# A change to a kernel

A Trainium2 kernel in raw Bass. Each change is traced through the code before it is run; then its result is given, and at the end why.

## The inputs

From the reference program:

~~~python
kernel_name = 'mk_gnn_resnorm_d2_gnn_r8_73b5a0'
~~~

The reference program's inputs, by name, type and shape:

~~~text
x: float32 [12500, 128]
src: int32 [200000]
dst: int32 [200000]
L0_gnn_W_heads: float32 [8, 128, 64]
L0_gnn_a_heads: float32 [8, 128]
L0_gnn_gamma_h: float32 [8, 64]
L0_gnn_beta_h: float32 [8, 64]
L0_gnn_W_out: float32 [512, 128]
L0_gnn_a_out: float32 [256]
L0_gnn_gamma_o: float32 [128]
L0_gnn_beta_o: float32 [128]
L0_gnn_W_res: float32 [128, 128]
L0_gnn_b_res: float32 [128]
L1_gnn_Wl0: float32 [128, 128]
L1_gnn_Wr0: float32 [128, 128]
L1_gnn_b0: float32 [128]
L1_gnn_g0: float32 [128]
L1_gnn_be0: float32 [128]
L1_gnn_rm0: float32 [128]
L1_gnn_rv0: float32 [128]
L1_gnn_Wl1: float32 [128, 128]
L1_gnn_Wr1: float32 [128, 128]
L1_gnn_b1: float32 [128]
L1_gnn_g1: float32 [128]
L1_gnn_be1: float32 [128]
L1_gnn_rm1: float32 [128]
L1_gnn_rv1: float32 [128]
~~~

## The kernel

This version passes the check below. Parts that the changes do not touch are left out, as marked.

~~~python
from contextlib import ExitStack
import numpy as np
import concourse.bass as bass
from concourse import mybir
F32 = mybir.dt.float32
I32 = mybir.dt.int32
I16 = mybir.dt.int16
BF16 = mybir.dt.bfloat16
ALU = mybir.AluOpType
ACT = mybir.ActivationFunctionType
AX = mybir.AxisListType.X
ds = bass.ds
N = 12500
E = 200000
D = 128
H = 8
DH = 64
NP_ = 125
NT = N // NP_
TC = 4
CH = TC * NP_
NC = N // CH
EP = 128
TH = 8
PAIRS = TH // 2
SB = -(-E // (2 * TH * EP))
ET = SB * 2 * TH
RING = 4
TRIPS = 2 * SB // RING
NOWHERE = 2 * N
NPAIR = ET // 2
WIN = 22
NS = 5
SN = N // NS
NV = NS + 1
WHOLE = NS
SW = SN + WIN
NW = N + WIN
HP = H // 2
NFC = SN // CH
FB = 4
KB = 64
# ... lines 43 to 49 left out
NEVER = 50000.0
ROUND = 12582912.0
# ... lines 52 to 57 stand in the diff
ROW0 = D + H
ROW1 = D + 1
# ... lines 60 to 64 left out
BIG = 1e30
class Links:
    def __init__(self, eng, sem, base=0):
        self.eng, self.sem, self.base, self.k = eng, sem, base, 0
    def __call__(self, ins):
        self.k += 1
        ins.then_inc(self.sem, 1)
        self.eng.wait_ge(self.sem, self.base + self.k)
# ... lines 73 to 79 left out
def by_pairs(eng, first, lagged, second):
    def round_(e, chunks, before):
        for u in chunks[:1]:
            first(e, u)
        for u in before:
            lagged(e - 2, u)
        for u in chunks[1:]:
            first(e, u)
        for u in chunks:
            second(e, u)
# ... lines 90 to 95 left out
def by_four(eng, *stages):
    with eng.Fori(0, NC // 4) as i:
        for first in (0, 2):
            for stage in stages:
                for u in (first, first + 1):
                    stage(i * 4, u)
    for first in range(0, NC % 4, 2):
        for stage in stages:
            for u in range(first, min(first + 2, NC % 4)):
                stage(NC // 4 * 4, u)
def by_four_from_table(eng, in_table, *stages):
    for lo, hi, table in ((0, in_table, True), (in_table, NC // 4, False)):
# ... lines 108 to 112 left out
    for first in range(0, NC % 4, 2):
# ... lines 114 to 116 left out
def by_lagged_pairs(eng, in_table, round_):
    def four(e, lead, first_old, second_old):
        round_(e, (0, 1), (-2, -1) if lead else (), first_old)
        round_(e, (2, 3), (0, 1), second_old)
    four(0, False, True, True)
    with eng.Fori(1, in_table) as i:
        four(i * 4, True, True, True)
    four(in_table * 4, True, True, False)
    with eng.Fori(in_table + 1, NC // 4) as i:
        four(i * 4, True, False, False)
    last = range(NC % 4)
    round_(NC // 4 * 4, last, (-2, -1), False)
    round_(NC // 4 * 4, (), last, False)
def gnn_kernel(nc, x, src_t, dst_t, dst, W_heads, a_heads, gamma_h, beta_h, W_out, a_out, gamma_o, beta_o,
               W_res, b_res, Wl0, Wr0, b0, g0, be0, rm0, rv0, Wl1, Wr1, b1, g1, be1, rm1, rv1, out):
    ctx = ExitStack()
    with ctx:
# ... lines 134 to 137 left out
        def part(buf, p, at, *dims):
            n = int(np.prod(dims))
            names = "abc"[:len(dims)]
            v = buf[0:p, at:at + n]
            if len(dims) == 1:
                return v
            return v.rearrange(f"p ({' '.join(names)}) -> p {' '.join(names)}", **dict(zip(names, dims)))
        def sem(name):
            return ctx.enter_context(nc.semaphore(name))
        def dram(name, shape, dt=F32):
            return nc.dram_tensor(name, shape, dt).ap()
        t_gat0 = dram("t_gat0", (N, ROW0))
# ... lines 150 to 153 left out
        edges_d = dram("edges_d", (EP, ET, COLS), BF16)
# ... lines 155 to 157 left out
        win0_d = dram("win0_d", (NW, 3 * K0), BF16)
        win1_d = dram("win1_d", (NW, 3 * K1), BF16)
        bnd0_d = dram("bnd0_d", (NP_, NT * H))
# ... lines 161 to 164 left out
        acc = sb("acc", [128, H * SW])
# ... lines 166 to 168 left out
        dstf = sb("dstf", [EP, ET], I16)
# ... lines 170 to 174 left out
        rows_all = sb("rows", [EP, RING * TH * ROW0])
# ... lines 176 to 188 left out
        smax = sb("smax", [EP, TH, H])
        wgt = sb("wgt", [EP, 2, TH, H])
        rhs = sb("rhs", [EP, 2, TH, H * WIN])
        s1col = sb("s1col", [EP, 1])
        roff = sb("roff", [EP, 1])
        ident = sb("ident", [128, 128])
        identb = sb("identb", [128, 128], BF16)
        iota_w = sb("iota_w", [EP, WIN])
        ones = sb("ones", [128, CH])
# ... lines 198 to 202 left out
        w_sb = acc[:, 14400:14400 + H * DH].rearrange("p (h j) -> p h j", h=H)
        wz = sb("wz", [128, H, DH])
        a_bc = acc[:, 16384:16384 + 2 * H * DH].rearrange("p (h j) -> p h j", h=H)
        wa = sb("wa", [128, 2 * H])
        prod = acc[:, 0:HP * D]
# ... lines 208 to 223 left out
        stg = sb("stg", [128, FB, CH])
        vrow = sb("vrow", [128, 2, 5, D])
        col1 = sb("col1", [128, 2 * H])
        amax = sb("amax", [128, H])
        a8 = sb("a8", [H, 1])
        t8 = sb("t8", [H, H])
        nsc = part(acc, NP_, 0, NT, 2 * H)
        nwin = part(acc, NP_, 2048, NT, K0)
        nlr = part(acc, NP_, 4096, NT, H)
        nres = part(acc, NP_, 5120, NT, K0)
        nw3 = acc[0:NP_, 7168:7168 + NT * 3 * K0 // 2].bitcast(BF16).rearrange("p (t k) -> p t k", t=NT)
# ... lines 235 to 243 left out
        NCAND = 4 * NS + NV
        cand = sb("cand", [SB, NCAND])
        ccol = sb("ccol", [NCAND, 1])
        lh = sb("lh", [1, NCAND])
        limits = sb("limits", [1, 2 * NS + NV])
        trips = sb("trips", [1, 2, NS])
        xt = part(acc, NP_, 12544, 4, TC, D)
        ht = part(acc, NP_, 12544 + 4 * TC * D, 4, TC, D)
        zt = part(acc, NP_, 12544 + 4 * TC * D, 4, TC, D)
        rowb = part(acc, NP_, 12544 + 4 * TC * D, 2, TC, ROW0)
        xT = part(acc, 128, 17664, 2, CH)
# ... lines 255 to 257 left out
        bnode, dnode, rest = (part(acc, NP_, at, NT * H) for at in (13600, 18488, 15700))
# ... lines 259 to 275 left out
        srci = acc[0:EP, 18400:18400 + ET].bitcast(I32)
        src_q, dst_q = (acc[0:EP, 8192 + i * ET:8192 + (i + 1) * ET] for i in range(2))
        edges_b = den[0:EP, 5000:5000 + COLS * ET // 2].bitcast(BF16).rearrange("p (t k) -> p t k", k=COLS)
        keys_at = 5000 + COLS * ET // 2
        edge_keys = den[0:EP, keys_at:keys_at + (NC + 1 + ET) // 2].bitcast(I16)
        same_key = den[0:EP, 10600:10600 + ET // 2].bitcast(BF16)
        earlier = den[0:EP, 11400:11400 + ET // 2].bitcast(BF16)
        tile_max = part(acc, SB, 7424, 2 * TH)
        tile_lt = part(acc, SB, 10240, NT, 2 * TH)
        tile_n = part(acc, SB, 7460, NT)
# ... lines 286 to 344 left out
                  .bitcast(BF16).rearrange("p (g s) -> p g s", g=GP) for u in range(2)]
        h_src = [rows_all[0:NP_, u * (EP * GP // 2):(u + 1) * (EP * GP // 2)].bitcast(BF16) for u in range(2)]
# ... lines 347 to 352 stand in the diff
        lnst = sb("lnst", [NP_, 2, TC, 6])
        lnmv = sb("lnmv", [NP_, 2, TC, 2])
        lnr = sb("lnr", [NP_, 2, TC])
        lnb = sb("lnb", [NP_, 2, TC])
        psa = psb("psa", [128, 4, 512])
        psc = psb("psc", [128, 4, 512])
        p_oht = psc[:, 0, :].bitcast(BF16).rearrange("p (t n) -> p t n", t=TH)
# ... lines 360 to 365 stand in the diff
        cst_l = sem("cst_l")
        alone = sem("alone")
        phase = sem("phase")
        sp_in = sem("sp_in")
        sp_out = sem("sp_out")
        dve_l = sem("dve_l")
# ... lines 372 to 381 stand in the diff
        bn_ready = sem("bn_ready")
        bias_ps = sem("bias_ps")
        idx_in = [sem(f"idx_in{i}") for i in range(RING)]
        rows_in = {p: [sem(f"rows_in_{p}{i}") for i in range(n)] for p, n in (("g0", RING), ("g1", RING), ("s0", 2), ("s1", 2))}
        adw_in = [sem(f"adw_in{i}") for i in range(2)]
        ohb_ready = sem("ohb_ready")
        oh_ready = sem("oh_ready")
# ... lines 389 to 403 left out
        den_clear = sem("den_clear")
        rng_done = sem("rng_done")
        def phase_sems(name, plain, primed=()):
            S = {k: sem(f"{name}_{k}") for k in tuple(plain) + tuple(primed)}
            S["primed"] = [S[k] for k in primed]
            return S
        n_x = phase_sems("n_x", ("in0", "in1", "in2", "in3", "xps", "row", "out0", "out1"), ("xsb", "mps", "msb", "stored"))
        n_bn = phase_sems("n_bn", ("in0", "in1", "bc"), ("row", "stat"))
        n_msg = phase_sems("n_msg", ("in0", "in1", "bc", "out0", "out1", "scored", "own"), ("nrm", "mps", "zt", "tps", "row", "stored"))
        den_sems = phase_sems("n_d", ("cp", "dif", "ex", "parts", "rs"), ("ps", "dn", "tps", "rt"))
        n_den = [dict(den_sems, turn=k + 1, base=k * NC) for k in range(2)]
        norm_plain = ("in0", "in1", "in2", "in3", "xps", "acp", "row", "out0", "out1",
                      "var", "std", "own_b")
        n_fin = phase_sems("n_f0", norm_plain, ("xsb", "mps", "msb", "stored"))
# ... lines 418 to 420 left out
        lst = phase_sems("ls", ("in", "read", "oh", "lt", "lts", "nps", "lt2", "pos", "ohp", "rhs", "sc", "ev", "tp", "ix", "out"))
        hyb = phase_sems("h", ("ohs", "ohd", "gps", "ev", "seg", "comb", "var", "std", "norm", "own"),
                         ("turn", "at", "ht", "mps", "used"))
        h_in = {k: [sem(f"h_{k}_in{u}") for u in range(2)] for k in ("lists", "idx", "own", "rows")}
        h_out = [sem(f"h_out{u}") for u in range(2)]
        act_l = sem("act_l")
# ... lines 427 to 435 stand in the diff
                longest = eng.value_load(of, min_val=1, max_val=N + WIN)
                with eng.Fori(0, longest, WIN) as w0:
# ... lines 438 to 474 left out
        def value(eng, reg, most=MAX_HALVES):
# ... lines 476 to 507 left out
        def rows_of(table, c):
            return table[ds(c * CH, CH), :].rearrange("(t p) w -> p t w", p=NP_)
# ... lines 510 to 541 left out
        def pool_step(eng, layer):
            n0 = NT * layer
            def gathers(e, k):
                u = k % 2
                eng.wait_ge(h_in["idx"][u], (e + n0) * 8 + 16 * (k // 2 + 1))
                if later(e, k):
                    eng.wait_ge(hyb["seg"], e + (n0 + k - 1))
                    eng.sem_inc(alone, 1)
# ... lines 550 to 557 left out
        def pool_store(eng, S, primed, src, table, width):
            def store(e, u):
                eng.wait_ge(S["row"], e + (u + 1 + primed))
                eng.dma_start(rows_of(table, e + u), src[:, u % 2, :, 0:width]).then_inc(S[f"out{u % 2}"], 16)
            def stored(e, u):
# ... lines 563 to 568 stand in the diff
                eng.wait_ge(S["row"], e + (u + 1))
                eng.dma_start(rows_of(t_sage0, e + u), zt[:, u % 4, :, :]).then_inc(S[f"out{u % 2}"], 16)
                eng.dma_start(rows_of(t_parts[0][AHEAD:, :], e + u), fin_parts(e, u, table)).then_inc(S[f"out{u % 2}"], 16)
            def stored(e, u, table):
                eng.wait_ge(S[f"out{u % 2}"], e * 16 + 32 * (u // 2 + 1))
                eng.sem_inc(S["stored"], 1)
            by_four_from_table(eng, KB // (4 * TC), store, stored)
        @block.gpsimd
        def _(eng):
# ... lines 578 to 581 left out
            eng.memset(ones[:, :], 1.0).then_inc(cst, 1)
# ... lines 583 to 622 left out
            for S in (n_x, n_bn, n_msg, den_sems, n_fin, hyb):
# ... lines 624 to 637 stand in the diff
            phase_end(eng, 4)
            pool_store(eng, dict(n_msg, row=n_msg["scored"]), 0, rowb, t_gat1, ROW1)
# ... lines 640 to 651 left out
        def sp_pass(eng, spec, regs, bases, lists=None):
# ... lines 653 to 686 left out
            def run(s0, v, lo, hi, w0):
                def front(b, slot, first):
# ... lines 689 to 694 left out
                    for q in range(PAIRS):
# ... lines 696 to 698 left out
                        eng.dma_start(adw[:, half, q, 0:3 * k], spec["window"][ds(at + s0, WIN), :]).then_inc(adw_in[half], 16)
                def main(b, slot, next_front):
# ... lines 701 to 710 left out
                    load_idx(slot, eng.snap(nxt[1], min_val=0, max_val=(2 * SB - spec["slots"]) // spec["unit"]))
# ... lines 712 to 717 stand in the diff
                    eng.dma_start(y1_d[p, :, ds(s * SN + ck * CH, CH)], stg[:, u, :]).then_inc(fl_out[u], 16)
# ... lines 719 to 721 left out
            eng.reg_add(ni, ni, 1)
# ... lines 723 to 728 stand in the diff
            for slot in range(spec["slots"]):
                eng.wait_ge(idx_in[slot], value(eng, ni) * 16)
            eng.sem_inc(alone, 1)
        def sp_step(eng, layer):
# ... lines 733 to 746 left out
            def own(e, k):
                u = k % 2
                if later(e, k):
                    eng.wait_ge(hyb["used"], e + (n0 + k + 1))
                eng.dma_start(h_h[u], node_rows((t_sage0, t_sage1)[layer], e + k)).then_inc(h_in["own"][u], 16)
                if layer:
                    eng.dma_start(h_x[u], node_rows(t_sage0, e + k)).then_inc(h_in["own"][u], 16)
# ... lines 754 to 759 left out
        def sp_node(eng, S, first, second=None):
            def load(e, u):
                eng.wait_ge(S["msb"], e + (u + 1))
                eng.dma_start(xt[:, u, :, :], rows_of(first, e + u)).then_inc(S[f"in{u}"], 16)
                if second is not None:
                    eng.dma_start(ht[:, u, :, :], rows_of(second, e + u)).then_inc(S[f"in{u}"], 16)
            by_four(eng, load)
# ... lines 767 to 769 left out
        def _(eng):
# ... lines 771 to 776 left out
            n_in, n_out = [0], [0]
# ... lines 778 to 780 left out
            def store(dst_, src_):
                eng.dma_start(dst_, src_).then_inc(sp_out, 16)
                n_out[0] += 1
            def store_windows(table, k):
                store(table[0:N, :].rearrange("(t p) c -> p t c", p=NP_), nw3[:, :, 0:3 * k])
                store(table[N:NW, :], nw3[0:WIN, 0, 0:3 * k])
# ... lines 787 to 793 left out
            load(go[:, :], gamma_o.rearrange("(p o) -> p o", o=1))
# ... lines 795 to 819 stand in the diff
            load(bnode[:, :], bnd0_d)
            load(ao_bc, a_out.rearrange("(o r j) -> o r j", o=1, r=2).to_broadcast([NP_, 2, D]))
            def load_chunk(e, u):
                eng.wait_ge(n_bn["stat"], e + (u + 1))
                eng.dma_start(y1[:, u, :, :], chunk(y1_d, (e + u) * CH)).then_inc(n_bn[f"in{u}"], 16)
# ... lines 825 to 827 left out
            def load_again(e, u):
                eng.wait_ge(n_msg["mps"], e + (u + 1))
                eng.dma_start(y1[:, u, :, :], chunk(y1_d, (e + u) * CH)).then_inc(n_msg[f"in{u}"], 16)
            by_chunk(eng, load_again)
            eng.wait_ge(win_ready, 2)
# ... lines 833 to 851 left out
            for layer, spec in enumerate((S0, S1)):
                for k in range(0, KB, KB // 4) if layer else ():
                    rows_k = t_parts[layer][AHEAD + k * NP_:AHEAD + (k + KB // 4) * NP_, :]
                    load(table1[:, k:k + KB // 4, :], rows_k.rearrange("(k p) n -> p k n", p=NP_))
                sp_pass(eng, spec, regs, bases)
                eng.wait_ge(sp_in, 16 * n_in[0])
# ... lines 858 to 864 stand in the diff
        def act_lists(eng, regs):
# ... lines 866 to 868 left out
            def squares(first):
# ... lines 870 to 872 left out
                if first:
                    eng.wait_ge(lst["pos"], n)
                    eng.wait_ge(lst["sc"], n)
# ... lines 876 to 908 left out
        def act_pass(eng, spec, nf, nm, nxt, lists=None):
# ... lines 910 to 912 left out
            def front(b, slot, first):
                half = slot % 2
                f = count(eng, nf, MAX_HALVES)
                if h == 1:
                    eng.wait_ge(oh_ready, f)
                    eng.activation(ohb[:, half, :, :], oh[:, half, :, :], ACT.Copy).then_inc(ohb_ready, 1)
                eng.wait_ge(oht_ps, f)
                eng.activation(oht[:, :, :], p_oht[0:WIN, :, 0:EP], ACT.Copy).then_inc(oht_sb, 1)
            def main(b, slot, next_front):
# ... lines 922 to 929 left out
                if lists and half == 1:
                    counted(value(eng, lists[0], MAX_BLOCKS))
# ... lines 932 to 937 stand in the diff
                    eng.wait_ge(fl_free, s * NCHUNK + (i + 1))
                    eng.activation(stg[:, u, :], psa[:, u, 0:CH], ACT.Copy).then_inc(fl_sb, 1)
# ... lines 940 to 972 left out
        def act_node(eng, S):
# ... lines 974 to 983 left out
            def round_(e, now, old, table):
                for u in now:
                    copies(e, u)
                for u in old:
                    deviation(e, u)
# ... lines 989 to 1027 left out
        def _(eng):
# ... lines 1029 to 1032 left out
            eng.wait_ge(cst, 12)
            eng.activation(identb[:, :], ident[:, :], ACT.Copy)
# ... lines 1035 to 1048 stand in the diff
            act_den(eng, n_den[0], H)
            act_reciprocals(eng, n_den[0], H)
# ... lines 1051 to 1053 left out
            def add_bias(e, u):
                eng.wait_ge(S["mps"], e + (u + 3))
                eng.wait_ge(S["tps"], e + (u + 1))
                eng.activation(mT[u], psa[0:D, u, 0:CH], ACT.Identity, bias=bcol[:, 0:1]).then_inc(S["zt"], 1)
            def copy_rows(e, u):
                eng.wait_ge(S["tps"], e + (u + 3))
                eng.wait_ge(S["stored"], e + (u + 1))
                eng.activation(rowb[:, u, :, 0:D], psa[0:NP_, 2 + u, 0:TC * D].rearrange("p (t n) -> p t n", t=TC),
                               ACT.Copy).then_inc(S["row"], 1)
# ... lines 1063 to 1081 left out
        def pe_pass(eng, spec, regs, lists=None):
# ... lines 1083 to 1192 left out
        def pe_step(eng, layer):
# ... lines 1194 to 1237 left out
            def step(e, t):
# ... lines 1239 to 1246 left out
                        products(e, t - 2)
                for g in range(GP, GT) if there(e, t - 1) else ():
# ... lines 1249 to 1258 stand in the diff
                eng.wait_ge(S["cp"], e + (S["base"] + u + 1))
                eng.sem_inc(alone, 1)
# ... lines 1261 to 1275 left out
        def pe_transpose(eng, S, tile, loads):
            def stage(e, u):
                eng.wait_ge(S[f"in{u}"], e * (4 * loads) + 16 * loads)
                eng.wait_ge(S["xsb"], e + (u + 1))
                for t in range(TC):
                    last = eng.transpose(psc[:, u % 2, t * NP_:(t + 1) * NP_], tile[:, u, t, :], ident[0:NP_, 0:NP_])
                last.then_inc(S["xps"], 1)
            return stage
        def pe_node(eng, S, tile, loads, weights):
# ... lines 1285 to 1295 left out
            def round_(e, now, old, table):
                for u in now:
                    turn(e, u)
                for u in old:
                    turn_back(e, u)
                for u in now:
                    products(e, u)
            by_lagged_pairs(eng, KB // (4 * TC), round_)
        @block.tensor
        def _(eng):
            regs = [eng.alloc_register(f"{n}_pe") for n in ("nb", "nf", "nm", "nk", "nxt")]
            lists = eng.alloc_register("lists_pe")
            nwins.extend(eng.alloc_register(f"nwin{i}_pe") for i in range(2))
# ... lines 1309 to 1330 stand in the diff
            pe_pass(eng, G0, regs)
            phase_end(eng, 3)
# ... lines 1333 to 1340 left out
            def spread_heads(e, u):
                eng.wait_ge(n_bn["row"], e + (u + 1))
                spread_chunk((psa, psc)[u], e, u).then_inc(n_bn["bc"], 1)
            by_chunk(eng, spread_heads)
            eng.wait_ge(bn_ready, 1)
            for p in range(HP):
                last = eng.matmul(p_den[0:D, 0:1], woa[:, p, :], shf[:, p:p + 1], start=(p == 0), stop=(p == HP - 1))
            last.then_inc(bias_ps, 1)
            phase_end(eng, 4)
            S = n_msg
            def spread_again(e, u):
                eng.wait_ge(S["nrm"], e + (u + 2))
                spread_chunk(psc, e, u).then_inc(S["bc"], 1)
            def messages(e, u):
# ... lines 1355 to 1358 left out
                last.then_inc(S["mps"], 1)
            def turn_messages(e, u):
                eng.wait_ge(S["zt"], e + (u + 3))
                eng.wait_ge(S["row"], e + (u + 1))
# ... lines 1363 to 1390 left out
        def dve_pass(eng, spec, regs, bases, lists=None):
# ... lines 1392 to 1720 left out
        def _(eng):
# ... lines 1722 to 1725 left out
                eng.reg_mov(r, 0)
# ... lines 1727 to 1739 stand in the diff
                link(eng.tensor_copy(nwin[:, :, 0:h], sc))
                link(eng.tensor_copy(bnode[:, 0:NT * h].rearrange("p (t h) -> p t h", h=h), nwin[:, :, h:2 * h]))
# ... lines 1742 to 1751 stand in the diff
                if k:
                    eng.wait_ge(den_clear, k)
                    eng.sem_inc(alone, 1)
# ... lines 1755 to 1760 stand in the diff
            link(eng.tensor_reduce(gmax[:, :], by_pair, axis=AX, op=ALU.max))
# ... lines 1762 to 1770 left out
            eng.sem_inc(tables, 1)
# ... lines 1772 to 1778 left out
            for s in range(NS):
                link(ts(tch[:, 0, :], bmn[:, 1, :], float(s * SN), None, ALU.is_ge))
                link(ts(tch[:, 1, :], bmn[:, 0, :], float((s + 1) * SN), None, ALU.is_lt))
                link(tt(tch[:, 2, :], tch[:, 0, :], tch[:, 1, :], ALU.mult))
# ... lines 1783 to 1796 stand in the diff
            link(ts(lo, lo, -1.0, float(2 * SB), ALU.mult, ALU.add))
            link(ts(lo, lo, float(2 * SB - 1), None, ALU.min))
# ... lines 1799 to 1805 left out
            link(eng.scalar_tensor_tensor(hi, n_trips, float(RING), lo, ALU.mult, ALU.add))
# ... lines 1807 to 1856 stand in the diff
            def denominators(S, h):
# ... lines 1858 to 1862 left out
                eng.wait_ge(S["dn"], S["base"] + NC + 2)
                eng.sem_inc(alone, 1)
# ... lines 1865 to 1883 left out
                eng.sem_inc(S["parts"], 1)
# ... lines 1885 to 1905 left out
            def batch_norm(n, gamma, beta, k):
# ... lines 1907 to 1911 left out
                link(tt(shf[:, 0:n], beta, shf[:, 0:n], ALU.subtract))
            batch_norm(HP, gh[:, :], bh[:, :], 1)
            for p in range(HP):
                link(ts(wob[:, p, :], woa[:, p, :], scl[:, p:p + 1], None, ALU.mult))
            eng.sem_inc(bn_ready, 1)
            eng.wait_ge(bias_ps, 1)
            link(eng.tensor_copy(bcol[:, :], p_den[0:D, 0:1]))
            phase_end(eng, 4)
            S = n_msg
            def normalise_again(e, u):
# ... lines 1922 to 1924 left out
                tt(yv, yv, psc[:, :, 0:CH], ALU.mult).then_inc(S["nrm"], 1)
            def row_scores(e, u):
                own = Links(eng, S["own"], (e + u) * 5)
                eng.wait_ge(S["row"], e + (u + 3))
                z = rowb[:, u, :, 0:D]
                for r in range(2):
                    last = tt(a_prod[r], z, ao_bc[:, r, :].unsqueeze(1).to_broadcast([NP_, TC, D]), ALU.mult)
                    if r == 0:
                        last.then_inc(S["own"], 1)
                        own.k += 1
                own(last)
                for r in range(2):
                    last = eng.tensor_reduce(nsc[:, ds((e + u) * TC, TC), r], a_prod[r], axis=AX, op=ALU.add)
                    if r == 0:
                        last.then_inc(S["own"], 1)
                        own.k += 1
                own(last)
                own(ts(rowb[:, u, :, D], nsc[:, ds((e + u) * TC, TC), 0], 1.0, None, ALU.mult))
# ... lines 1943 to 1949 stand in the diff
            link(eng.memset(s1col[:, :], float(N)))
            link(eng.memset(roff[:, :], 0.0))
# ... lines 1952 to 1961 left out
            dve_max(1, smax[:, :, 0:1], 4, EP)
            denominators(n_den[1], 2)
            both = dnode[:, 0:2 * NT].rearrange("p (t h) -> p t h", h=2)
            link(eng.tensor_copy(dn1, both[:, :, 0]))
            eng.wait_ge(row_ps, 4)
            link(ts(broken[:, 0:1], psc[:, 3, 0:1], float(E), None, ALU.is_equal))
            link(ts(broken[:, 1:2], psc[:, 3, 1:2], 0.0, None, ALU.is_equal))
            link(tt(broken[:, 0:1], broken[:, 0:1], broken[:, 1:2], ALU.mult))
            link(ts(roff1[:, :], broken[:, 0:1], NEVER, None, ALU.mult))
# ... lines 1971 to 1979 left out
            def normalise(e, u):
                S = n_bn
                eng.wait_ge(S["bc"], e + (NC + u + 1))
# ... lines 1983 to 1995 left out
            def layer_norm(S):
# ... lines 1997 to 2002 left out
                def centre(e, u):
                    own = Links(eng, S["own_a"], (e + u) * 4 + NC * 5)
# ... lines 2005 to 2008 left out
                    eng.sem_inc(S["msb"], 1)
# ... lines 2010 to 2018 left out
                def scale(e, u, table):
                    own = Links(eng, S["own_b"], (e + u) * 8)
# ... lines 2021 to 2035 left out
                    eng.sem_inc(S["row"], 1)
                def round_(e, now, old, table):
                    for u in now:
                        residual(e, u)
                    for u in old:
                        centre(e, u)
                    for u in old:
                        scale(e, u, table)
# ... lines 2044 to 2063 left out
def kernel(x, src, dst, **weights):
# ... lines 2065 to 2070 left out
    src, dst = whole_blocks(src, 0), whole_blocks(dst, NOWHERE)
# ... lines 2072 to 2092 left out
~~~

## The check

Each version is built for the chip and then run in the instruction-level simulator with its race detector on. The run must end, and the outputs must be finite and agree with the reference within bounds. A version can fail by a data race, a semaphore race, a deadlock, NaN or inf, wrong values, a read of memory that it has not written, or a refusal by the build. The simulator fills memory that was never written with NaN and refuses most reads of bytes that still belong to an earlier tile.

## Change 1, to the kernel above

~~~diff
--- before.py
+++ after.py
@@ -52,6 +52,7 @@
 MID = -(EP - 1) / 2
 COLS = 6
 AHEAD = NP_ + 1
+WT = 22
 LV = 2 * GT + TP
 K0 = 2 * H + 1
 K1 = 3
@@ -347,6 +348,12 @@
         ao_bc = rhs[0:NP_, 0, 0:2, 0:D]
         a_prod = [rhs[0:NP_, 1, r * TC:(r + 1) * TC, 0:D] for r in range(2)]
         mT = [stg[:, u, :] for u in range(2)]
+        x_rows = part(rows_all, NP_, 0, 4, TC, D)
+        x_rowb = part(rows_all, NP_, 4 * TC * D, 4, TC, ROW0)
+        x_turned = [stg[:, u, :] for u in range(4)]
+        nw3_first = nw3[:, 0:WT, 0:3 * K0]
+        nw3_others = stg[:, :, :].rearrange("p b n -> p (b n)").bitcast(BF16)[0:NP_, 0:(NT - WT) * 3 * K0].rearrange(
+            "p (t k) -> p t k", k=3 * K0)
         oh_dst1 = rows_all[:, 2 * TH * ROW0:2 * TH * ROW0 + (GT * NP_ + 1) // 2].bitcast(BF16)[:, 0:GT * NP_].rearrange("p (g n) -> p g n", g=GT)
         oh_dst = [stg[:, :, :].rearrange("p b n -> p (b n)").bitcast(BF16)[:, 0:GT * NP_].rearrange("p (g n) -> p g n", g=GT),
                   oh_dst1]
@@ -360,6 +367,7 @@
         p_turn = [psc[:, u, :].bitcast(BF16).rearrange("p (t n) -> p t n", t=2 * TC) for u in range(2)]
         p_src_t = psa[0:GP, 3, 128:192].bitcast(BF16)
         p_adx = psc[:, 1, :]
+        p_limits = psa[:, 2, :]
         p_den = psc[:, 2, :]
         p_dens = (psc[:, 2, :], psc[:, 3, :])
         cst = sem("cst")
@@ -372,10 +380,10 @@
         col_sb = sem("col_sb")
         row_ps = sem("row_ps")
         tables = sem("tables")
-        mx_part = sem("mx_part")
-        mx_t = sem("mx_t")
-        mx_diag = sem("mx_diag")
-        mx_bc = sem("mx_bc")
+        edges_out = sem("edges_out")
+        win_out = sem("win_out")
+        mx_sb = sem("mx_sb")
+        mx_ps = sem("mx_ps")
         win_ready = sem("win_ready")
         sqrt_arg = sem("sqrt_arg")
         sqrt_done = sem("sqrt_done")
@@ -427,9 +435,11 @@
         dup_l = sem("dup_l")
         block = ctx.enter_context(nc.Block())
         ENGINES = 5
+        LOADS_1 = 16 * 11
+        WINDOWS_STORED = 7
         def phase_end(eng, k):
             eng.drain().then_inc(phase, 1)
-            eng.wait_ge(phase, ENGINES * k)
+            eng.wait_ge(phase, ENGINES * (k - 1))
         def node_ranges(eng, spec, run, after=None):
             def rounds(s0, v, lo, hi):
                 of = gen_i[0:1, 0:1] if spec.get("rest") else lohi[0:1, ds(v + 2 * NS, 1)]
@@ -563,6 +573,20 @@
                 eng.wait_ge(S[f"out{u % 2}"], e * 8 + 16 * (u // 2 + 1))
                 eng.sem_inc(S["stored"], 1)
             by_four(eng, store, stored)
+        def pool_x_rows(eng):
+            S = n_x
+            def store(e, u):
+                eng.wait_ge(S["row"], e + (u + 1))
+                eng.dma_start(rows_of(t_gat0, e + u), x_rowb[:, u % 4, :, :]).then_inc(S[f"out{u % 2}"], 16)
+            def stored(e, u):
+                eng.wait_ge(S[f"out{u % 2}"], e * 8 + 16 * (u // 2 + 1))
+                eng.sem_inc(S["stored"], 1)
+            def round_(e, now, old, table):
+                for u in now:
+                    store(e, u)
+                for u in old:
+                    stored(e, u)
+            by_lagged_pairs(eng, KB // (4 * TC), round_)
         def pool_fin(eng):
             S = n_fin
             def store(e, u, table):
@@ -624,14 +648,15 @@
                 for s_ in S["primed"]:
                     eng.sem_inc(s_, 2)
             eng.sem_inc(n_fin["stored"], 2)
+            eng.sem_inc(n_x["stored"], 2)
+            eng.sem_inc(n_x["mps"], 2)
             eng.sem_inc(lst["out"], 48)
             eng.sem_inc(lst["read"], 1)
             for s_ in h_out:
                 eng.sem_inc(s_, 16)
             for S in (n_x, n_fin):
                 eng.sem_inc(S["msb"], 2)
-            phase_end(eng, 1)
-            pool_store(eng, n_x, 0, rowb, t_gat0, ROW0)
+            pool_x_rows(eng)
             phase_end(eng, 2)
             pool_pass(eng, G0, ni, nk, fst)
             phase_end(eng, 3)
@@ -712,6 +737,8 @@
                 first_of_next(v, lo, w0)
                 halves(eng, spec, lo, hi, nxt[0], front, main)
             def after(s):
+                eng.wait_ge(sp_out, 16 * WINDOWS_STORED)
+                eng.sem_inc(alone, 1)
                 for i in range(NCHUNK):
                     p, ck, u = i % HP, i // HP, i % FB
                     eng.wait_ge(fl_sb, s * NCHUNK + (i + 1 + FB))
@@ -723,6 +750,9 @@
             first = eng.value_load(lohi[0:1, NS:NS + 1], min_val=0, max_val=2 * SB - RING) if spec["parts"] else 0
             for slot in range(spec["slots"]):
                 load_idx(slot, first)
+            if spec["parts"]:
+                eng.wait_ge(win_out, 48)
+                eng.sem_inc(alone, 1)
             node_ranges(eng, spec, run, after)
             for c in TAIL_LISTS if lists else ():
                 list_load(c)
@@ -795,25 +825,37 @@
             load(bo[:, :], beta_o.rearrange("(p o) -> p o", o=1))
             load(bres[:, :], b_res.rearrange("(n o) -> n o", o=1))
             load(srci, src_t)
+            def load_x(e, u):
+                eng.wait_ge(n_x["msb"], e + (u + 1))
+                eng.dma_start(x_rows[:, u, :, :], rows_of(x, e + u)).then_inc(n_x[f"in{u}"], 16)
+            for u in range(4):
+                load_x(0, u)
             eng.wait_ge(cst, 12)
             for parts in t_parts:
                 store(parts[0:AHEAD, 0:2 * D], zeros[0:AHEAD, :].bitcast(BF16))
                 store(parts[0:AHEAD, 2 * D:D3], zeros[0:AHEAD, 0:D // 2].bitcast(BF16))
-            eng.wait_ge(tables, 1)
+            for u in range(4):
+                load_x(4, u)
+            eng.wait_ge(tables, 2)
             store(base_d.rearrange("v (p q) -> p v q", p=SB), tb_bi[:, :, :])
             store(baser_d.rearrange("v (p q) -> p v q", p=SB), tb_ri[:, :, :])
             eng.wait_ge(sp_out, 16 * n_out[0])
             load(basei, base_d.rearrange("(o v) q -> o (v q)", o=1).to_broadcast([EP, NV * NPAIR]))
             load(baser[:, :], baser_d.rearrange("(o v) q -> o (v q)", o=1))
+            with eng.Fori(2, NC // 4) as i:
+                for u in range(4):
+                    load_x(i * 4, u)
+            for u in range(NC % 4):
+                load_x(NC // 4 * 4, u)
+            eng.wait_ge(tables, 3)
+            eng.dma_start(edges_d, edges_b).then_inc(edges_out, 16)
+            eng.wait_ge(win_ready, 1)
+            eng.dma_start(win0_d[0:WT * NP_, :].rearrange("(t p) c -> p t c", p=NP_), nw3_first).then_inc(win_out, 16)
+            eng.dma_start(win0_d[N:NW, :], nw3_first[0:WIN, 0, :]).then_inc(win_out, 16)
+            eng.dma_start(bnd0_d, bnode).then_inc(win_out, 16)
+            store(win0_d[WT * NP_:N, :].rearrange("(t p) c -> p t c", p=NP_), nw3_others)
+            assert n_out[0] == WINDOWS_STORED
             eng.wait_ge(sp_in, 16 * n_in[0])
-            phase_end(eng, 1)
-            sp_node(eng, n_x, x)
-            eng.wait_ge(tables, 2)
-            store(edges_d, edges_b)
-            eng.wait_ge(win_ready, 1)
-            store_windows(win0_d, K0)
-            store(bnd0_d, bnode)
-            eng.wait_ge(sp_out, 16 * n_out[0])
             phase_end(eng, 2)
             sp_pass(eng, G0, regs, bases)
             phase_end(eng, 3)
@@ -858,7 +900,6 @@
                 phase_end(eng, 9 + 2 * layer)
                 by_step(eng, sp_step(eng, layer))
                 phase_end(eng, 10 + 2 * layer)
-        LOADS_1 = 16 * 11
         LOADS_T = 16 * 13
         LOADS_4 = LOADS_T + 32
         LOADS_7 = LOADS_4 + 16 * (2 + 14 + 1)
@@ -932,6 +973,8 @@
                     store_idx(blk)
                     squares(False)
             def after(s):
+                eng.wait_ge(sp_out, 16 * WINDOWS_STORED)
+                eng.sem_inc(alone, 1)
                 for i in range(NCHUNK):
                     u = i % FB
                     eng.wait_ge(fl_ps, s * NCHUNK + (i + 1))
@@ -1035,14 +1078,26 @@
             eng.activation(selb[:, :, :], sel[:, :, :], ACT.Copy)
             eng.activation(onesb[:, :], ones[0:3, 0:128], ACT.Copy)
             eng.activation(upb[:, :], up[:, :], ACT.Copy)
-            phase_end(eng, 1)
             S = n_x
             def copy_x(e, u):
                 eng.wait_ge(S["mps"], e + (u + 1))
                 eng.wait_ge(S["xps"], e + (u + 1))
-                eng.activation(xT[:, u % 2, :], psc[:, u % 2, 0:CH], ACT.Copy).then_inc(S["xsb"], 1)
-            by_four(eng, copy_x)
+                eng.activation(x_turned[u % 4], psc[:, u % 2, 0:CH], ACT.Copy).then_inc(S["xsb"], 1)
+            def score_rows(e, u):
+                eng.wait_ge(S["stored"], e + (u + 1))
+                eng.activation(x_rowb[:, u % 4, :, 0:D], x_rows[:, u % 4, :, :], ACT.Copy)
+                eng.wait_ge(S["mps"], e + (u + 5))
+                sc = psa[0:NP_, u % 2, 0:TC * 2 * H].rearrange("p (t k) -> p t k", t=TC)
+                eng.activation(x_rowb[:, u % 4, :, D:D + H], sc[:, :, 0:H], ACT.Copy).then_inc(S["row"], 1)
+                eng.activation(nsc[:, ds((e + u) * TC, TC), :], sc, ACT.Copy).then_inc(S["msb"], 1)
+            def round_(e, now, old, table):
+                for u in now:
+                    copy_x(e, u)
+                for u in old:
+                    score_rows(e, u)
+            by_lagged_pairs(eng, KB // (4 * TC), round_)
             phase_end(eng, 2)
+            eng.wait_ge(edges_out, 16)
             act_clear(eng, H)
             act_pass(eng, G0, nf, nm, nxt)
             phase_end(eng, 3)
@@ -1249,10 +1304,10 @@
                     segment(e, t - 1, g)
             return step
         def pe_max(eng, h, k, parts):
-            eng.wait_ge(mx_part, k)
-            eng.transpose(p_den[0:h, 0:parts], col1[0:parts, 0:h], ident[0:parts, 0:parts]).then_inc(mx_t, 1)
-            eng.wait_ge(mx_diag, k)
-            eng.matmul(p_adx[:, 0:h], ones[0:h, 0:128], t8[0:h, 0:h], start=True, stop=True).then_inc(mx_bc, 1)
+            eng.wait_ge(mx_sb, 2 * k - 1)
+            eng.transpose(p_den[0:h, 0:parts], col1[0:parts, 0:h], ident[0:parts, 0:parts]).then_inc(mx_ps, 1)
+            eng.wait_ge(mx_sb, 2 * k)
+            eng.matmul(p_adx[:, 0:h], ones[0:h, 0:128], t8[0:h, 0:h], start=True, stop=True).then_inc(mx_ps, 1)
         def pe_den(eng, S, h):
             def turn(e, u):
                 eng.wait_ge(S["dn"], e + (S["base"] + u + 1))
@@ -1309,22 +1364,38 @@
             for r in regs + nwins:
                 eng.reg_mov(r, 0)
             eng.wait_ge(cst, 12)
-            eng.wait_ge(col_sb, 1)
-            eng.transpose(p_den[0:NCAND, 0:SB], cand[:, :], ident[0:SB, 0:SB]).then_inc(row_ps, 1)
-            eng.wait_ge(col_sb, 2)
-            eng.matmul(p_dens[1][0:1, 0:NT], ones[0:SB, 0:1], tile_n, start=True, stop=True).then_inc(row_ps, 1)
-            eng.wait_ge(col_sb, 3)
-            eng.matmul(p_adx[0:1, 0:NCAND], ccol[:, 0:1], ident[0:NCAND, 0:NCAND], start=True, stop=True).then_inc(row_ps, 1)
-            phase_end(eng, 1)
             S = n_x
+            turn_x = pe_transpose(eng, S, x_rows, 1)
             def node_scores(e, u):
                 eng.wait_ge(S["msb"], e + (u + 3))
                 eng.wait_ge(S["xsb"], e + (u + 3))
                 for t in range(TC):
-                    last = eng.matmul(psa[0:NP_, u % 2, t * 2 * H:(t + 1) * 2 * H], xT[:, u % 2, t * NP_:(t + 1) * NP_],
+                    last = eng.matmul(psa[0:NP_, u % 2, t * 2 * H:(t + 1) * 2 * H], x_turned[u % 4][:, t * NP_:(t + 1) * NP_],
                                       wa[:, :], start=True, stop=True)
                 last.then_inc(S["mps"], 1)
-            by_four(eng, pe_transpose(eng, S, xt, 1), node_scores)
+            def two_chunks(e, now, old):
+                for u in now:
+                    turn_x(e, u)
+                for u in old:
+                    node_scores(e, u)
+            def four_chunks(e, lead):
+                two_chunks(e, (0, 1), (-2, -1) if lead else ())
+                two_chunks(e, (2, 3), (0, 1))
+            eng.wait_ge(tables, 1)
+            four_chunks(0, False)
+            four_chunks(4, True)
+            eng.wait_ge(col_sb, 1)
+            eng.transpose(p_den[0:NCAND, 0:SB], cand[:, :], ident[0:SB, 0:SB])
+            eng.matmul(p_dens[1][0:1, 0:NT], ones[0:SB, 0:1], tile_n, start=True, stop=True).then_inc(row_ps, 2)
+            four_chunks(8, True)
+            four_chunks(12, True)
+            eng.wait_ge(col_sb, 2)
+            eng.matmul(p_limits[0:1, 0:NCAND], ccol[:, 0:1], ident[0:NCAND, 0:NCAND], start=True, stop=True).then_inc(row_ps, 1)
+            with eng.Fori(4, NC // 4) as i:
+                four_chunks(i * 4, True)
+            last = range(NC % 4)
+            two_chunks(NC // 4 * 4, last, (-2, -1))
+            two_chunks(NC // 4 * 4, (), last)
             eng.wait_ge(S["xsb"], NC + 2)
             pe_max(eng, H, 1, NP_)
             phase_end(eng, 2)
@@ -1727,13 +1798,13 @@
             link = Links(eng, dve_l)
             ts, tt = eng.tensor_scalar, eng.tensor_tensor
             def dve_max(h, src, k, parts):
-                eng.tensor_reduce(col1[0:parts, 0:h], src.rearrange("p m h -> p h m"), axis=AX, op=ALU.max).then_inc(mx_part, 1)
-                eng.wait_ge(mx_t, k)
+                eng.tensor_reduce(col1[0:parts, 0:h], src.rearrange("p m h -> p h m"), axis=AX, op=ALU.max).then_inc(mx_sb, 1)
+                eng.wait_ge(mx_ps, 2 * k - 1)
                 link(eng.tensor_reduce(a8[0:h, :], p_den[0:h, 0:parts], axis=AX, op=ALU.max))
-                ts(t8[0:h, 0:h], ident[0:h, 0:h], a8[0:h, 0:1], None, ALU.mult).then_inc(mx_diag, 1)
-                eng.wait_ge(mx_bc, k)
+                ts(t8[0:h, 0:h], ident[0:h, 0:h], a8[0:h, 0:1], None, ALU.mult).then_inc(mx_sb, 1)
+                eng.wait_ge(mx_ps, 2 * k)
                 link(eng.tensor_copy(amax[:, 0:h], p_adx[:, 0:h]))
-            def window_rows(h):
+            def window_rows(h, *pieces):
                 sc, k = nsc[:, :, h:2 * h], 2 * h + 1
                 link(tt(nlr[:, :, 0:h], sc, amax[0:NP_, 0:h].unsqueeze(1).to_broadcast([NP_, NT, h]), ALU.add))
                 link(eng.scalar_tensor_tensor(nwin[:, :, h:2 * h], nlr[:, :, 0:h], SLOPE, nlr[:, :, 0:h], ALU.mult, ALU.max))
@@ -1742,10 +1813,11 @@
                 link(eng.memset(nwin[:, :, 2 * h:2 * h + 1], 1.0))
                 rest = nwin[:, :, 0:k]
                 for r in range(3):
-                    link(eng.tensor_copy(nw3[:, :, r * k:(r + 1) * k], rest))
-                    if r < 2:
-                        link(tt(nres[:, :, 0:k], rest, nw3[:, :, r * k:(r + 1) * k], ALU.subtract))
-                        rest = nres[:, :, 0:k]
+                    for rows_w, t0, t1 in pieces:
+                        link(eng.tensor_copy(rows_w[:, :, r * k:(r + 1) * k], rest[:, t0:t1, :]))
+                        if r < 2:
+                            link(tt(nres[:, t0:t1, 0:k], rest[:, t0:t1, :], rows_w[:, :, r * k:(r + 1) * k], ALU.subtract))
+                    rest = nres[:, :, 0:k]
                 eng.sem_inc(win_ready, 1)
             def clear_sums(columns, k=None):
                 link(eng.memset(acc[:, 0:columns], 0.0))
@@ -1755,6 +1827,12 @@
             eng.wait_ge(cst, 12)
             eng.wait_ge(sp_in, LOADS_1)
             link(eng.tensor_copy(dstf[:, :], dsti))
+            link(eng.tensor_copy(wz[:, :, :], w_sb[:, :, :]))
+            for r in range(2):
+                pv = prod.rearrange("p (h j) -> p h j", h=H)
+                link(tt(pv, w_sb[:, :, :], a_bc[:, :, r * DH:(r + 1) * DH], ALU.mult))
+                link(eng.tensor_reduce(wa[:, r * H:(r + 1) * H], pv, axis=AX, op=ALU.add))
+            eng.sem_inc(tables, 1)
             link(eng.tensor_copy(pairs_f, pairs_i))
             by_pair = pairs_f.rearrange("p (q n) -> p q n", n=2 * EP)
             link(eng.tensor_reduce(gmin[:, :], by_pair, axis=AX, op=ALU.min))
@@ -1783,14 +1861,34 @@
                 for i in range(2):
                     link(tt(cand[:, 2 * (i * NS + s):2 * (i * NS + s) + 2], tch[:, 2, :], pidx[:, i, :], ALU.mult))
             eng.sem_inc(col_sb, 1)
-            eng.wait_ge(row_ps, 1)
+            for q, nodes, first in ((src_q, srci, 1.0), (dst_q, dstf[:, :], 0.0)):
+                link(ts(q, nodes, float(-(NP_ // 2)), 1.0 / NP_, ALU.add, ALU.mult))
+                link(ts(q, q, ROUND, None, ALU.add))
+                link(ts(q, q, first - ROUND, None, ALU.add))
+            link(eng.tensor_copy(edges_b[:, :, 2], src_q))
+            link(eng.tensor_copy(edges_b[:, :, 5], dst_q))
+            link(ts(edges_b[:, :, 3], src_q, KB + 0.5, None, ALU.is_lt))
+            link(eng.memset(edge_keys, -1.0))
+            link(eng.scalar_tensor_tensor(edge_keys[:, NC + 1:NC + 1 + ET], dst_q, 101.0, src_q, ALU.mult, ALU.add))
+            for col, q, nodes, back in ((1, src_q, srci, NP_ + 1.0), (0, dst_q, dstf[:, :], 1.0)):
+                link(eng.scalar_tensor_tensor(q, q, float(-NP_), nodes, ALU.mult, ALU.add))
+                link(ts(edges_b[:, :, col], q, back, None, ALU.add))
+            link(eng.memset(earlier, 0.0))
+            link(eng.memset(smax[:, :, :], -BIG))
+            link(eng.memset(s1col[:, :], float(SN)))
+            link(eng.memset(roff[:, :], 0.0))
+            eng.wait_ge(row_ps, 2)
             link(eng.tensor_reduce(ccol[:, :], p_den[0:NCAND, 0:SB], axis=AX, op=ALU.max))
             eng.sem_inc(col_sb, 1)
-            eng.wait_ge(row_ps, 2)
             link(ts(tstart[:, :], p_dens[1][0:1, 0:NT], float(ET - LT_), None, ALU.min))
-            eng.sem_inc(col_sb, 1)
+            with eng.Fori(0, NC) as c:
+                own = Links(eng, dup_l, c * 2)
+                own(tt(same_key, edge_keys[:, NC + 1:NC + 1 + ET], edge_keys[:, ds(NC - c, ET)], ALU.is_equal))
+                own(tt(earlier, earlier, same_key, ALU.add))
+            link(eng.tensor_copy(edges_b[:, :, 4], earlier))
+            eng.sem_inc(tables, 1)
             eng.wait_ge(row_ps, 3)
-            link(eng.tensor_copy(lh[:, :], p_adx[0:1, 0:NCAND]))
+            link(eng.tensor_copy(lh[:, :], p_limits[0:1, 0:NCAND]))
             by_half = lh[:, 0:4 * NS].rearrange("p (k h) -> p k h", h=2)
             link(tt(limits[:, 0:2 * NS], by_half[:, :, 0], by_half[:, :, 1], ALU.max))
             hi, lo, n_trips, last_lo = limits[:, 0:NS], limits[:, NS:2 * NS], trips[:, 0, :], trips[:, 1, :]
@@ -1807,50 +1905,24 @@
             link(ts(hi, hi, float(1 - RING), None, ALU.add))
             link(ts(limits[:, 2 * NS:], lh[:, 4 * NS:], 1.0, 1.0, ALU.add, ALU.max))
             link(eng.tensor_copy(lohi[:, :], limits[:, :]))
-            link(eng.tensor_copy(wz[:, :, :], w_sb[:, :, :]))
-            for r in range(2):
-                pv = prod.rearrange("p (h j) -> p h j", h=H)
-                link(tt(pv, w_sb[:, :, :], a_bc[:, :, r * DH:(r + 1) * DH], ALU.mult))
-                link(eng.tensor_reduce(wa[:, r * H:(r + 1) * H], pv, axis=AX, op=ALU.add))
-            for q, nodes, first in ((src_q, srci, 1.0), (dst_q, dstf[:, :], 0.0)):
-                link(ts(q, nodes, float(-(NP_ // 2)), 1.0 / NP_, ALU.add, ALU.mult))
-                link(ts(q, q, ROUND, None, ALU.add))
-                link(ts(q, q, first - ROUND, None, ALU.add))
-            link(eng.tensor_copy(edges_b[:, :, 2], src_q))
-            link(eng.tensor_copy(edges_b[:, :, 5], dst_q))
-            link(ts(edges_b[:, :, 3], src_q, KB + 0.5, None, ALU.is_lt))
-            link(eng.memset(edge_keys, -1.0))
-            link(eng.scalar_tensor_tensor(edge_keys[:, NC + 1:NC + 1 + ET], dst_q, 101.0, src_q, ALU.mult, ALU.add))
-            for col, q, nodes, back in ((1, src_q, srci, NP_ + 1.0), (0, dst_q, dstf[:, :], 1.0)):
-                link(eng.scalar_tensor_tensor(q, q, float(-NP_), nodes, ALU.mult, ALU.add))
-                link(ts(edges_b[:, :, col], q, back, None, ALU.add))
-            link(eng.memset(earlier, 0.0))
-            link(eng.memset(smax[:, :, :], -BIG))
-            link(eng.memset(s1col[:, :], float(SN)))
-            link(eng.memset(roff[:, :], 0.0))
             eng.wait_ge(sp_in, LOADS_T)
             link(eng.tensor_copy(basef[:, :, :].rearrange("p v q -> p (v q)"), basei))
-            phase_end(eng, 1)
             S = n_x
-            def score_rows(e, u):
-                eng.wait_ge(S[f"in{u}"], e * 4 + 16)
-                eng.wait_ge(S["stored"], e + (u + 1))
-                eng.tensor_copy(rowb[:, u % 2, :, 0:D], xt[:, u, :, :])
-                eng.wait_ge(S["mps"], e + (u + 3))
-                sc = psa[0:NP_, u % 2, 0:TC * 2 * H].rearrange("p (t k) -> p t k", t=TC)
-                eng.tensor_copy(rowb[:, u % 2, :, D:D + H], sc[:, :, 0:H]).then_inc(S["row"], 1)
-                eng.tensor_copy(nsc[:, ds((e + u) * TC, TC), :], sc).then_inc(S["msb"], 1)
-                own = Links(eng, dup_l, (e + u) * 2)
-                own(tt(same_key, edge_keys[:, NC + 1:NC + 1 + ET], edge_keys[:, ds(NC - (e + u), ET)], ALU.is_equal))
-                own(tt(earlier, earlier, same_key, ALU.add))
-            by_four(eng, score_rows)
+            eng.wait_ge(S["xsb"], 3)
+            eng.sem_inc(alone, 1)
+            for c0, c1 in ((9728, 13600), (14400, H * SW)):
+                link(eng.memset(acc[:, c0:c1], 0.0))
             eng.wait_ge(S["msb"], NC + 4)
-            link(eng.tensor_copy(edges_b[:, :, 4], earlier))
-            eng.sem_inc(tables, 1)
             dve_max(H, nsc[:, :, 0:H], 1, NP_)
-            window_rows(H)
+            window_rows(H, (nw3_first, 0, WT), (nw3_others, WT, NT))
             phase_end(eng, 2)
-            clear_sums(H * SW, 1)
+            link(eng.memset(acc[:, 0:7168], 0.0))
+            eng.wait_ge(win_out, 48)
+            eng.sem_inc(alone, 1)
+            for c0, c1 in ((7168, 9728), (13600, 14400)):
+                link(eng.memset(acc[:, c0:c1], 0.0))
+            eng.wait_ge(den_clear, 1)
+            eng.sem_inc(alone, 1)
             dve_pass(eng, G0, regs, bases)
             phase_end(eng, 3)
             dve_max(H, smax[:, :, :], 2, EP)
@@ -1943,7 +2015,7 @@
                 eng.sem_inc(S["scored"], 1)
             by_pairs(eng, normalise_again, row_scores, lambda e, u: None)
             dve_max(1, nsc[:, :, 0:1], 3, NP_)
-            window_rows(1)
+            window_rows(1, (nw3, 0, NT))
             phase_end(eng, 5)
             clear_sums(NW, 2)
             link(eng.memset(smax[:, :, :], -BIG))
~~~

### Trace

1. The diff in order.
- `WT = 22`.
- New views: `x_rows`, `x_rowb` in `rows_all`; `x_turned`, `nw3_others` in `stg`; `nw3_first` in `acc`; `p_limits` in psa bank 2.
- The four `mx_*` semaphores become `mx_sb`, `mx_ps`; `edges_out`, `win_out` are new. `phase_end` waits for `ENGINES * (k - 1)`.
- Pool: `pool_x_rows` replaces `pool_store`, with two more on `n_x["stored"]` and `n_x["mps"]`.
- `after` waits on `sp_out`, and the window pass waits on `win_out`.
- SP: x loads move among the set-up loads; the windows are stored in pieces.
- ACT takes `score_rows`. PE interleaves chunks with the set-up products. DVE is reordered, with the duplicate search in its own loop and the clears split.

2. `phase_end`. All five engines drop `phase_end(eng, 1)`. The first is now k = 2 and waits for 5, which is one increment from each engine. The count agrees.

3. Sizes. `x_rows` takes 4·4·128 = 2048 words and `x_rowb` 4·4·136 = 2176, in total 4224 of the 4·8·136 = 4352 in `rows_all`. `nw3_others` takes 78·51 = 3978 bf16 of the 4·500·2 = 4000 in `stg`. `nw3_first` ends at 7168 + 561. All fit.

4. x chunk handshakes, NC = 25.
- `msb`, `mps` and `stored` start at 4, `xsb` at 2.
- `load_x` of chunk c needs `msb` c+1, so `score_rows` c−4: four `x_rows` slots.
- `turn_x` needs `xsb` c+1, so copy c−2: two psc banks.
- `copy_x` needs `mps` c+1, so products c−4: four `x_turned` slots.
- `node_scores` needs `msb` c+3, so scores c−2: two psa banks.
- `score_rows` needs `mps` c+5, the products of c itself.
- For c = 24, `in0` must reach 24·4 + 16 = 112 = 7·16, and seven loads use slot 0. These agree.

5. Could the new order deadlock? SP issues loads 0 to 3 and the set-up loads, then loads 4 to 7, before it waits for `tables` 2. DVE reaches `tables` 1 from `LOADS_1` alone, so PE can start. Load 6 needs scores of chunk 2, whose products follow turns 4 and 5, and those need only loads 4 and 5. PE then gives `row_ps` 2 after chunks 0 to 7 have been turned. The printed `tables` increment before `cand` releases SP for loads 8 onward. No cycle is visible.

6. PSUM banks. The x loop uses psa 0, 1 and psc 0, 1. The set-up products use psc 2, 3 and psa 2. `p_adx` in psc 1 is written only after `xsb` reaches NC + 2. No bank clashes.

7. `nw3_others` lies over `x_turned`. DVE writes it after `msb` reaches NC + 4, when every score, hence every product, is done. ACT's flush writes to `stg` wait for `sp_out` 112. The stores number four from `t_parts`, two bases and one window piece, which makes seven, as the assert says. That closes.

8. Window clears. DVE clears 7168 to 9728 and 13600 to 14400 only after `win_out` 48, the three stores from `nw3_first` and `bnode`. Range 0 of the pass reads rows near 0 to 2521, below 22·125 = 2750; the later rows come after the `sp_out` wait in `after`. The prefetch lines between ranges are left out.

9. `mx_sb` and `mx_ps` alternate: 2k−1 for the column, 2k for the diagonal, with each side waiting in turn. Each wait has one possible increment.

10. Now `pool_x_rows`. The store increments `S[f"out{u % 2}"]` by 16, and `stored` waits `e * 8 + 16 * (u // 2 + 1)`. The round is "for u in now: store(e, u)" and then "for u in old: stored(e, u)". By hand:
- Round one: stores 0 and 1, on `out0` and `out1`. No `stored`.
- Round two: stores 2 and 3, again on `out0` and `out1`, then `stored(0, 0)` waits `out0` ≥ 16.
Is chunk 0's DMA known to have finished before chunk 2's is issued? Store 2 waits only for `row` 3, which comes from `score_rows(2)`. That waits for `stored` ≥ 3, and `stored` is primed to 4, so no completed store is needed.

11. So two DMAs, each of 16 on `out0`, are in flight while a wait asks for 16. The removed `by_four(eng, store, stored)` waited for each pair before it issued the next, so one DMA at a time used each semaphore. The Trainium skill's DMA page says that each of the 16 engines posts its own +1, that they finish independently, and that two DMAs in flight on one semaphore can let the wait pass before the earlier one has landed.

12. Does the negative index or a later trip close it? At e = 4 with u = −2, `out0` must reach 32 + 0 = 32 for chunks 0 and 2, while chunk 4 has already been issued on `out0`. In the middle, e = 12, u = −2 waits for 96 after seven stores (112) have been issued. At the end e = 24, u = −2 waits for 192, with store 24 already issued for 208. Only the last `stored(24, 0)`, at 208, waits for all of them. The thresholds count the right chunks, but they do not identify which DMA supplied the increments.

13. Consequence. `stored` 5 lets ACT's `score_rows(4)` write `x_rowb` slot 0, which chunk 0's store may still be reading. The same ambiguous wait can thus end as a data race on `x_rowb`. The Trainium skill states no completion order between two DMAs on one queue that would close this.

14. Weighing. Sizes, banks, phase counts and the other handshakes hold as far as they are printed. The `out0`/`out1` wait is ambiguous from the second round on, near the start of the run. It is a semaphore race first; the overwrite of `x_rowb` follows from it. The forecast is a semaphore race. The doubt is whether the detector treats stores of one queue as ordered.

Verdict before the run: it fails with a semaphore race (chance of passing: 25 in 100).

### Result

The version failed with a semaphore race.

~~~text
SemaphoreRace: Pool (I-148) waits for semaphore $165 n_x_out0 >= 16, which can be met by Pool (I-140) (incremented it to 16) and also by Pool (I-144) (incremented it to 32): on hardware the wait may pass after either.
~~~

## Trying a fix

Steps 10 and 11 found this: I-140 is chunk 0's store (16) and I-144 chunk 2's (32), both on $165 `n_x_out0` before `stored(0, 0)` waits for 16. Waiting for the old pair before storing the new one cures both parities without more semaphores.

~~~diff
--- before.py
+++ after.py
@@ -583,8 +583,8 @@
                 eng.sem_inc(S["stored"], 1)
             def round_(e, now, old, table):
+                for u in old:
+                    stored(e, u)
                 for u in now:
                     store(e, u)
-                for u in old:
-                    stored(e, u)
             by_lagged_pairs(eng, KB // (4 * TC), round_)
         def pool_fin(eng):
~~~

Chunk c+2 is now issued after the wait for chunk c, so `out0` and `out1` each carry one DMA. Thresholds 16 to 208 stay right, and each old store was already issued, so no cycle arises. Four `x_rowb` slots remain. No semaphore or space is added. The doubt is a later fault this stop hid: the split clears, the repeated `sp_out` wait, or the window stores beside the first range. Chance of passing: 76 in 100.

The patched version passed the check.

The run confirms that storing after the old pair's wait cures the semaphore race, with no further fault found; the patched version was not run on a chip. The swap orders more than needed: chunk c+2's store now waits for chunk c's to land, so two pairs no longer overlap, and Pool's sequence of stores and waits is again that of the removed `by_four(eng, store, stored)`. One semaphore for each of the four `x_rowb` slots, with matching thresholds, is another place to mend, if two more semaphores fit.

## Why change 1 failed

Between DMAs on one semaphore, an increment that a wait for a count did not count is safe only when it is ordered after the wait or after the increments that the wait counted. Chunk 2's had neither order. The Trainium skill's DMA page agrees. `by_four(eng, store, stored)` gave the first order before the change.

A chip could be harmed (not run): an early `stored` 5 lets `score_rows(4)` overwrite `x_rowb` slot 0 while chunk 0's store still reads it.

The trace in hindsight. The trace's forecast was right, and steps 10 and 11 decided it. The thresholds of step 12 hold when recounted: 32 for chunks 0 and 2, 96 with 112 issued, 192 with 208 issued. Step 8 rested in part on left-out prefetch lines, and step 7 on a `t_parts` whose length is not printed, though the assert of seven agrees. Step 14's doubt is settled: the detector did not take the `n_x_out0` increments of these two stores issued by Pool as ordered. The `x_rowb` overwrite of step 13 was not reported by a run; the patched version removes its cause, because each wait now precedes the next store on its semaphore.

To carry over. When a store loop is changed so that its completion wait lags by a round, count the DMAs in flight per completion semaphore: at a count below the total of both, one shared by two of them cannot tell which has finished, even if the threshold counts the right chunks. A wait for the total of all the DMAs issued on it is safe.
